# A change to a kernel

A Trainium2 kernel in raw Bass. Each change is traced through the code before it is run; then its result is given, and at the end why.

## The inputs

From the reference program:

~~~python
kernel_name = 'mk_flamingo_gated_d2_seqx_r8_1dc51c'
~~~

The reference program's inputs, by name, type and shape:

~~~text
x: float32 [4, 256, 128]
ctx_1024: float32 [4, 256, 128]
g_xattn: float32 [2]
g_ffn: float32 [2]
L0_xattn_Wq: float32 [128, 128]
L0_xattn_Wk: float32 [128, 128]
L0_xattn_Wv: float32 [128, 128]
L0_xattn_gru_wih: float32 [384, 128]
L0_xattn_gru_whh: float32 [384, 128]
L0_xattn_gru_bih: float32 [384]
L0_xattn_gru_bhh: float32 [384]
L0_xattn_slot_norm_w: float32 [128]
L0_xattn_input_norm_w: float32 [128]
L0_ffn_gate_w: float32 [8, 128]
L0_ffn_We: float32 [8, 128, 128]
L1_xattn_Wq: float32 [128, 64]
L1_xattn_bq: float32 [64]
L1_xattn_Wk: float32 [128, 64]
L1_xattn_bk: float32 [64]
L1_xattn_Wv: float32 [128, 64]
L1_xattn_bv: float32 [64]
L1_xattn_Wo: float32 [1024, 128]
L1_xattn_bo: float32 [128]
L1_ffn_W1: float32 [8, 128, 512]
L1_ffn_b1: float32 [8, 512]
L1_ffn_W2: float32 [8, 512, 128]
L1_ffn_b2: float32 [8, 128]
L1_ffn_Wr: float32 [128, 8]
L1_ffn_br: float32 [8]
~~~

## The kernel

This version passes the check below. Parts that the changes do not touch are left out, as marked.

~~~python
import concourse.bass as bass
from concourse import mybir
from contextlib import ExitStack
def flamingo_gated_two_layer_kernel(
    nc: bass.Bass,
    x_in: bass.AP, ctx_in: bass.AP, g_xattn: bass.AP, g_ffn: bass.AP,
    a0_Wq: bass.AP, a0_Wk: bass.AP, a0_Wv: bass.AP,
    gru_wih: bass.AP, gru_whh: bass.AP, gru_bih: bass.AP, gru_bhh: bass.AP,
    slot_norm_w: bass.AP, input_norm_w: bass.AP,
    f0_gate_w: bass.AP, f0_We: bass.AP,
    a1_Wq: bass.AP, a1_bq: bass.AP, a1_Wk: bass.AP, a1_bk: bass.AP,
    a1_Wv: bass.AP, a1_bv: bass.AP, a1_Wo: bass.AP, a1_bo: bass.AP,
    f1_W1: bass.AP, f1_b1: bass.AP, f1_W2: bass.AP, f1_b2: bass.AP,
    f1_Wr: bass.AP, f1_br: bass.AP,
    out: bass.AP,
):
    f32 = mybir.dt.float32
    f32r = mybir.dt.float32r
    u32 = mybir.dt.uint32
    ALU = mybir.AluOpType
    ACT = mybir.ActivationFunctionType
    AX_X = mybir.AxisListType.X
    B, S, D = x_in.shape
    T = B * S
    P = 128
    NT = T // P
    HT = NT // 2
    HW = HT * P
    BH = B // 2
    MT = S // P
    G3 = 3
    NE = f0_We.shape[0]
    DH = a1_Wq.shape[1]
    NHEAD = a1_Wo.shape[0] // DH
    HID = f1_W1.shape[2]
    NC = HID // P
    ITERS = 3
    SCALE = float(D) ** -0.5
    QSCALE = float(DH) ** -0.5
    RMS_EPS, LN_EPS = 1e-6, 1e-5
    R_BIH, R_BHH, R_SW, R_IW = 0, 3, 6, 7
    NROW_A = 8
    R_BQ, R_BK, R_BV, R_B1 = 0, 1, 2, 3
    R_B2 = R_B1 + NE * NC
    R_GW = R_B2 + NE
    NROW = R_GW + NE
# ... lines 47 to 52 left out
    with ctx:
        def sb(name, shape, dt=f32):
            return ctx.enter_context(nc.sbuf_tensor(name, shape, dt))
        def sem(name):
            return ctx.enter_context(nc.semaphore(name))
# ... lines 58 to 110 left out
        crs = sb("crs", [P, NT])
        slots = sb("slots", [P, T])
        sq = sb("sq", [P, T])
        sn = sb("sn", [P, T])
# ... lines 115 to 119 left out
        E = sb("E", [P, NT, S])
# ... lines 121 to 127 left out
        hn = sb("hn", [P, T])
        zg = sb("zg", [P, T])
        zs = sb("zs", [P, T])
        t1 = sb("t1", [P, T])
        t2 = sb("t2", [P, T])
# ... lines 133 to 138 left out
        vo1 = updT[:, :].rearrange("p (t d) -> p t d", t=NT)
        pT1 = [hn, zg]
        acc = t1
        odd_acc = sb("odd_acc", [P, NT, D])
# ... lines 143 to 168 left out
        NH = 4
# ... lines 170 to 173 left out
        PS = ctx.enter_context(nc.psum_tensor("PS", [P, 8, 512], f32))
        SC = PS[:, 0:4, :].rearrange("p (h b) c -> p h b c", h=2)
        R_, Z_, XN_, HN_ = 4, 5, 6, 7
        gates_dram = nc.dram_tensor("gates_dram", [NE, T], f32, kind="Internal").ap()
# ... lines 178 to 185 left out
        vecT, vec_ready, tg_ready, bias_ready = sem("vecT"), sem("vec_ready"), sem("tg_ready"), sem("bias_ready")
        we0_high, we0_ready, bias_added = sem("we0_high"), sem("we0_ready"), sem("bias_added")
        slotsT_ps, gw_split, xh_ready, xl_ready = (sem(n) for n in ("slotsT_ps", "gw_split", "xh_ready", "xl_ready"))
        mq_ps, mq_ready, wT_ps, wT_ready, gxw_ps, gxw_ready = (sem(n) for n in (
            "mq_ps", "mq_ready", "wT_ps", "wT_ready", "gxw_ps", "gxw_ready"))
        css_ready, cse_ready, crs_ready, pn_ready = sem("css_ready"), sem("cse_ready"), sem("crs_ready"), sem("pn_ready")
        pnT_ps, pnT_ready, kq_ps, kq_ready = sem("pnT_ps"), sem("pnT_ready"), sem("kq_ps"), sem("kq_ready")
        wos_step, gT1_ps, gT1_ready = sem("wos_step"), sem("gT1_ps"), sem("gT1_ready")
        wv1T_ps, wv1T_ready, wvo_ps, wvo_ready = sem("wv1T_ps"), sem("wv1T_ready"), sem("wvo_ps"), sem("wvo_ready")
        ctxT_ps, ctxT_ready, kT1_ps, kT1_ready = sem("ctxT_ps"), sem("ctxT_ready"), sem("kT1_ps"), sem("kT1_ready")
        vo1_ps, vo1_ready, ob_ps, ob_ready = sem("vo1_ps"), sem("vo1_ready"), sem("ob_ps"), sem("ob_ready")
        ln_var = [sem(f"ln_var{k}") for k in range(4)]
        ln_rstd = [sem(f"ln_rstd{k}") for k in range(4)]
        ln_norm = [sem(f"ln_norm{k}") for k in range(4)]
        ln_back = [sem(f"ln_back{k}") for k in range(4)]
        ln_out = [sem(f"ln_out{k}") for k in range(4)]
        slots_ready, sq_ready, ms_ps, mse_ready, rst_ready, rb_ps, sn_ready = (sem(n) for n in (
            "slots_ready", "sq_ready", "ms_ps", "mse_ready", "rst_ready", "rb_ps", "sn_ready"))
        score_ps, max_ready, exp_ready, pv_ready, upd_ps, upd_tok_ready, updT_ps, updT_ready = (sem(n) for n in (
            "score_ps", "max_ready", "exp_ready", "pv_ready", "upd_ps", "upd_tok_ready", "updT_ps", "updT_ready"))
        gr_ps, gn_ps, gz_ps, tr_ready, tz_ready, cand_in, cand_ready = (sem(n) for n in (
            "gr_ps", "gn_ps", "gz_ps", "tr_ready", "tz_ready", "cand_in", "cand_ready"))
        ghn_ps, cand_state = sem("ghn_ps"), sem("cand_state")
        hn_ready, zg_ready, zs_ready = sem("hn_ready"), sem("zg_ready"), sem("zs_ready")
        dve_step, dve_loop = sem("dve_step"), sem("dve_loop")
        lg0_ps, dl_ready, ed_ready, gw0_ready, y0_ps, y0_read, y0_sum = (sem(n) for n in (
            "lg0_ps", "dl_ready", "ed_ready", "gw0_ready", "y0_ps", "y0_read", "y0_sum"))
        q1_ps, q1_ready, s1_ps, max1_ready, exp1_ready, p1_ready, pT1_ps, pT1_ready, o1_ps = (sem(n) for n in (
            "q1_ps", "q1_ready", "s1_ps", "max1_ready", "exp1_ready", "p1_ready", "pT1_ps", "pT1_ready", "o1_ps"))
        gate_sum, lg1_ps, sh_ready, ex_ready, gw1_ready = (sem(n) for n in (
            "gate_sum", "lg1_ps", "sh_ready", "ex_ready", "gw1_ready"))
        w_high, w_ready, w1_ps, hh_ready, gelu_ready, hl_ready, h_used, w1_ready, w2_high, y1_gated, y1_added = (sem(n) for n in (
            "w_high", "w_ready", "w1_ps", "hh_ready", "gelu_ready", "hl_ready", "h_used", "w1_ready", "w2_high", "y1_gated", "y1_added"))
        oT_ps, o_ready = sem("oT_ps"), sem("o_ready")
        block = ctx.enter_context(nc.Block())
        def cols(h):
            return slice(h * HW, (h + 1) * HW)
        def tiles(h):
            return slice(h * HT, (h + 1) * HT)
        def tiled(ap, n=HT):
            return ap.rearrange("p (t d) -> p t d", t=n)
        def row(v):
            return v.rearrange("(a d) -> a d", a=1)
        row_loads_a = [
            (R_BIH, G3, gru_bih.rearrange("(g d) -> g d", d=P)),
            (R_BHH, G3, gru_bhh.rearrange("(g d) -> g d", d=P)),
            (R_SW, 1, row(slot_norm_w)),
# ... lines 233 to 286 left out
        def _(pool):
# ... lines 288 to 292 left out
            pool.wait_ge(id_clear, 1)
            pool.affine_select(out=ident[:, :], in_=ident[:, :], compare_op=ALU.not_equal, fill=1.0,
                               base=0, pattern=[[-1, P]], channel_multiplier=1).then_inc(id_ready, 1)
            pool.iota(iota8[:, :], pattern=[[1, NE]], base=0, channel_multiplier=0,
                      allow_small_or_imprecise_dtypes=True).then_inc(consts, 1)
            pool.wait_ge(consts, 2)
            for h in range(2):
                pool.wait_ge(ln_var[0], h + 1)
                pool.tensor_tensor(rs[:, 0, tiles(h)], ve[:, 0, tiles(h)], neg_half[:, 0:HT],
                                   ALU.pow).then_inc(ln_rstd[0], 1)
            pool.wait_ge(cse_ready, 1)
            pool.tensor_tensor(crs[:, :], cse[:, :], neg_half[:, :], ALU.pow).then_inc(crs_ready, 1)
            def slot_rstd(n, h):
                pool.wait_ge(mse_ready, n)
                pool.tensor_tensor(rst[:, tiles(h)], mse[:, tiles(h)], neg_half[:, 0:HT],
                                   ALU.pow).then_inc(rst_ready, 1)
            slot_rstd(1, 0)
            pool.wait_ge(ld_f0, 32)
            pool.tensor_copy(we0h[:, :, :], we0[:, :, :]).then_inc(we0_high, 1)
            pool.tensor_copy(wrh[:, :], wr1[:, :]).then_inc(we0_high, 1)
            pool.wait_ge(we0_high, 2)
            pool.tensor_tensor(we0l[:, :, :], we0[:, :, :], we0h[:, :, :].bitcast(f32), ALU.subtract).then_inc(we0_ready, 1)
            pool.tensor_tensor(wrl[:, :], wr1[:, :], wrh[:, :].bitcast(f32), ALU.subtract).then_inc(we0_ready, 1)
            def keep_slots(n, h):
                pool.wait_ge(zg_ready, n)
                pool.tensor_tensor(zs[:, cols(h)], zg[:, cols(h)], slots[:, cols(h)], ALU.mult).then_inc(zs_ready, 1)
            def slot_trip(it, first=False):
                if not first:
                    slot_rstd(2 * it + 1, 0)
                slot_rstd(2 * it + 2, 1)
                keep_slots(2 * it + 1, 0)
                keep_slots(2 * it + 2, 1)
            slot_trip(0, True)
            pool.wait_ge(ld_a1, 64)
            n, k = NHEAD, 0
            while n > 1:
                n //= 2
                k += 1
                pool.tensor_tensor(wo1[:, 0:n, :], wo1[:, 0:n, :], wo1[:, n:2 * n, :], ALU.add).then_inc(wos_step, 1)
                pool.wait_ge(wos_step, k)
            with pool.Fori(1, ITERS) as it:
                slot_trip(it)
            def token_rstd(k):
                for h in range(2):
                    pool.wait_ge(ln_var[k], h + 1)
                    pool.tensor_tensor(rs[:, k, tiles(h)], ve[:, k, tiles(h)], neg_half[:, 0:HT],
                                       ALU.pow).then_inc(ln_rstd[k], 1)
            def split_weights(i, s, first):
                pool.wait_ge(ld_ffn[s], 32 * i + 32)
                if not first:
                    pool.wait_ge(w1_ps, NC * (2 * i + s - 1))
                    pool.wait_ge(gelu_ready, NC * (2 * i + s - 1))
                pool.tensor_tensor(w1h[s][:, :], w1r[s][:, :], ones[:, :].to_broadcast([P, HID]), ALU.mult).then_inc(w_high, 1)
                pool.tensor_copy(b1s[s][:, :], vec[:, bass.ds(R_B1 + NC * (2 * i + s), NC)]).then_inc(w_high, 1)
                pool.wait_ge(w_high, 2 * (2 * i + s) + 2)
                pool.tensor_tensor(w1l[s][:, :], w1r[s][:, :], w1h[s][:, :].bitcast(f32), ALU.subtract).then_inc(w1_ready, 1)
                if not first:
                    pool.wait_ge(h_used, NC * (2 * i + s - 1))
                    pool.wait_ge(y1_gated, 2 * (2 * i + s - 1))
                pool.tensor_tensor(w2h[s][:, :, :], w2r[s][:, :, :],
                                   ones[:, :].rearrange("p (a b) -> p a b", a=1).to_broadcast([P, NC, D]), ALU.mult).then_inc(w2_high, 1)
                pool.tensor_copy(b2s[s][:, :], vec[:, bass.ds(R_B2 + 2 * i + s, 1)]).then_inc(w2_high, 1)
                pool.wait_ge(w2_high, 2 * (2 * i + s) + 2)
                pool.tensor_tensor(w2l[s][:, :, :], w2r[s][:, :, :], w2h[s][:, :, :].bitcast(f32), ALU.subtract).then_inc(w_ready, 2)
# ... lines 357 to 367 left out
            with pool.Fori(1, NE // 2) as i:
                for s in range(2):
                    split_weights(i, s, False)
        @block.scalar
        def _(act):
# ... lines 373 to 377 left out
            act.wait_ge(ln_back[0], 1)
            act.activation(slots[:, cols(0)], PS[:, 0, :], ACT.Copy).then_inc(slots_ready, 1)
            act.wait_ge(slots_ready, 1)
            act.activation(sq[:, cols(0)], slots[:, cols(0)], ACT.Square).then_inc(sq_ready, 1)
            act.wait_ge(pnT_ps, 1)
            act.activation(pnT[:, cols(0)], PS[:, 1, :], ACT.Copy).then_inc(pnT_ready, 1)
            act.wait_ge(ln_back[0], 2)
            act.activation(slots[:, cols(1)], PS[:, 2, :], ACT.Copy).then_inc(slots_ready, 1)
            act.wait_ge(pnT_ps, 2)
            act.activation(pnT[:, cols(1)], PS[:, 3, :], ACT.Copy).then_inc(pnT_ready, 1)
# ... lines 388 to 392 left out
            for n, (bank, dst) in enumerate(((Z_, wihT), (XN_, whhT))):
                act.wait_ge(wT_ps, n + 1)
                act.activation(dst[:, :], PS[:, bank, 0:G3 * D], ACT.Copy).then_inc(wT_ready, 1)
            def square_slots(n, h):
                act.wait_ge(slots_ready, n)
                act.activation(sq[:, cols(h)], slots[:, cols(h)], ACT.Square).then_inc(sq_ready, 1)
            def slot_exp(n, h, b):
                act.wait_ge(max_ready, 2 * n - 1 + b)
                for m in range(MT):
                    t = h * HT + b * MT + m
                    last = act.activation(E[:, t, :], SC[:, h, b, m * S:(m + 1) * S],
                                          ACT.Exp, bias=neg_max[:, t:t + 1], accum_out=row_sum[:, t:t + 1])
                last.then_inc(exp_ready, 1)
            def state_candidate(n, h):
                act.wait_ge(ghn_ps, n)
                act.activation(hn[:, cols(h)], PS[:, HN_, :], ACT.Identity, scale=0.5,
                               bias=b_hn[:, 0:1]).then_inc(hn_ready, 1)
            def copy_updates(n, h, b):
                c = slice(h * HW + b * S, h * HW + (b + 1) * S)
                act.wait_ge(updT_ps, 2 * n - 1 + b)
                act.activation(updT[:, c], SC[:, h, b, 0:S], ACT.Copy).then_inc(updT_ready, 1)
            def reset_gate(n, h):
                act.wait_ge(gr_ps, n)
                act.activation(tr[:, cols(h)], PS[:, R_, :], ACT.Tanh, scale=0.5,
                               bias=b_gate[:, 0:1]).then_inc(tr_ready, 1)
            def update_gate(n, h):
                act.wait_ge(gz_ps, n)
                act.activation(tz[:, cols(h)], PS[:, Z_, :], ACT.Tanh, scale=0.5,
                               bias=b_gate[:, 1:2]).then_inc(tz_ready, 1)
                act.wait_ge(tz_ready, n)
                act.activation(zg[:, cols(h)], tz[:, cols(h)], ACT.Copy, scale=0.5, bias=0.5).then_inc(zg_ready, 1)
            def candidate_tanh(n, h):
                act.wait_ge(cand_in, n)
                act.activation(nn[:, cols(h)], t2[:, cols(h)], ACT.Tanh,
                               bias=vec_a[:, R_BIH + 2:R_BIH + 3]).then_inc(cand_ready, 1)
            act.wait_ge(bias_ready, 1)
            def slot_trip(it, first=False):
                a, b = 2 * it + 1, 2 * it + 2
                if not first:
                    square_slots(a, 0)
                    state_candidate(a, 0)
                square_slots(b, 1)
                slot_exp(a, 0, 0)
                slot_exp(a, 0, 1)
                if first:
                    act.wait_ge(gxw_ps, 1)
                    act.activation(gxw[:, :], PS[:, XN_, 0:G3 * D], ACT.Copy,
                                   scale=vec_a[:, R_IW:R_IW + 1]).then_inc(gxw_ready, 1)
                    state_candidate(a, 0)
                state_candidate(b, 1)
                copy_updates(a, 0, 0)
                slot_exp(b, 1, 0)
                copy_updates(a, 0, 1)
                slot_exp(b, 1, 1)
                reset_gate(a, 0)
                update_gate(a, 0)
                copy_updates(b, 1, 0)
                candidate_tanh(a, 0)
                copy_updates(b, 1, 1)
                reset_gate(b, 1)
                update_gate(b, 1)
                candidate_tanh(b, 1)
            slot_trip(0, True)
            with act.Fori(1, ITERS) as it:
                slot_trip(it)
            act.wait_ge(ld_gate, 32)
            act.activation(tg[:, :], g_raw[:, :], ACT.Tanh).then_inc(tg_ready, 1)
            for h in range(2):
                act.wait_ge(ctxT_ps, h + 1)
                act.activation(ctxT[:, cols(h)], PS[:, 4 + h, :], ACT.Copy).then_inc(ctxT_ready, 1)
            act.wait_ge(wv1T_ps, 1)
            act.activation(wv1T[:, :], PS[0:DH, 6, 0:D], ACT.Copy).then_inc(wv1T_ready, 1)
            act.wait_ge(wvo_ps, 1)
            act.activation(wvo[:, :], PS[:, 7, 0:D], ACT.Copy).then_inc(wvo_ready, 1)
            def norm_high(k, h):
                act.wait_ge(ln_back[k], h + 1)
                act.activation(xh[:, cols(h)], PS[:, 2 * h + 1, :], ACT.Copy).then_inc(xh_ready, 1)
            def keys1(h):
                act.wait_ge(kT1_ps, h + 1)
                act.activation(kT1[:, cols(h)], PS[0:DH, 6 + h, :], ACT.Identity,
                               bias=vec[0:DH, R_BK:R_BK + 1]).then_inc(kT1_ready, 1)
            def values1(n, h):
                act.wait_ge(vo1_ps, n)
                act.activation(vo1[:, tiles(h), :], tiled(PS[:, 4 + h, :]), ACT.Copy,
                               scale=tg[:, 1:2]).then_inc(vo1_ready, 1)
# ... lines 478 to 509 left out
            act.activation(q1[:, :, :], q2[:, :, :], ACT.Exp).then_inc(ex_ready, 1)
            def expert_pair(i, first):
                for u in range(2 * NC):
                    s, c = u // NC, u % NC
                    n = 2 * NC * i + u + 1
                    if first and u == 2:
                        act.wait_ge(gT1_ps, 1)
                        act.activation(gT1[:, :], PS[0:NE, 6:8, :].rearrange("p a b -> p (a b)"),
                                       ACT.Copy).then_inc(gT1_ready, 1)
                    act.wait_ge(w1_ps, n)
                    if not (first and u < NH):
                        act.wait_ge(h_used, n - NH)
                    hid = PS[:, 2 * (u % 2):2 * (u % 2) + 2, :].rearrange("p a b -> p (a b)")
# ... lines 523 to 525 left out
            with act.Fori(1, NE // 2) as i:
                expert_pair(i, False)
        @block.vector
        def _(dve):
            steps = [0]
            def link(ins):
                steps[0] += 1
                ins.then_inc(dve_step, 1)
                dve.wait_ge(dve_step, steps[0])
            def ln_stats(k, h):
                for j in range(HT):
                    last = dve.bn_stats(st[:, k, h * HT + j, :], x_tok[:, h * HT + j, :])
                link(last)
                for j in range(HT):
                    last = dve.bn_aggr(mv[:, k, h * HT + j, :], st[:, k, h * HT + j, :])
                link(last)
                dve.tensor_scalar_add(ve[:, k, tiles(h)], mv[:, k, tiles(h), 1], LN_EPS).then_inc(ln_var[k], 1)
            def ln_normalise(k, h):
                dve.wait_ge(ln_rstd[k], h + 1)
                for j in range(HT):
                    t = h * HT + j
                    last = dve.tensor_scalar(xn_tok[:, t, :], x_tok[:, t, :], mv[:, k, t, 0:1], rs[:, k, t:t + 1],
                                             ALU.subtract, ALU.mult)
                last.then_inc(ln_norm[k], 1)
            def norm_low(k, h, n):
                dve.wait_ge(xh_ready, n)
                dve.tensor_tensor(xl[:, cols(h)], PS[:, 2 * h + 1, :], xh[:, cols(h)].bitcast(f32),
                                  ALU.subtract).then_inc(xl_ready, 1)
# ... lines 554 to 557 left out
            dve.wait_ge(css_ready, 1)
            dve.tensor_scalar(cse[:, :], css[:, :], 1.0 / D, RMS_EPS, ALU.mult, ALU.add).then_inc(cse_ready, 1)
            ln_normalise(0, 1)
            dve.wait_ge(vecA_ps, 1)
            dve.tensor_copy(vec_a[:, :], PS[:, HN_, 0:NROW_A]).then_inc(vecA_ready, 1)
            dve.wait_ge(vecA_ready, 1)
            dve.wait_ge(mq_ps, 1)
            dve.tensor_scalar(mq[:, :], PS[:, R_, 0:D], vec_a[:, R_IW:R_IW + 1], SCALE,
                              ALU.mult, ALU.mult).then_inc(mq_ready, 1)
            dve.wait_ge(crs_ready, 1)
            for h in range(2):
                dve.tensor_tensor(pn_tok[:, tiles(h), :], c_tok[:, tiles(h), :],
                                  crs[:, tiles(h)].rearrange("p (t a) -> p t a", a=1).to_broadcast([P, HT, D]),
                                  ALU.mult).then_inc(pn_ready, 1)
            link(dve.tensor_tensor(b_sum[:, :], vec_a[:, R_BIH:R_BIH + 2], vec_a[:, R_BHH:R_BHH + 2], ALU.add))
            dve.tensor_scalar_mul(b_hn[:, :], vec_a[:, R_BHH + 2:R_BHH + 3], 0.5)
            dve.tensor_scalar_mul(b_gate[:, :], b_sum[:, :], 0.5).then_inc(bias_ready, 1)
            def slot_ms(n, h):
                dve.wait_ge(ms_ps, n)
                dve.tensor_scalar_add(mse[:, tiles(h)], SC[:, h, 0, 0:HT], RMS_EPS).then_inc(mse_ready, 1)
            def slot_norm(n, h):
                dve.wait_ge(rb_ps, n)
                dve.tensor_tensor(sn[:, cols(h)], SC[:, h, 1, :], slots[:, cols(h)], ALU.mult).then_inc(sn_ready, 1)
            slot_ms(1, 0)
            slot_norm(1, 0)
            LOOP_STEPS = 2 * 7
            def slot_trip(it, first=False):
                k = [0]
                def loop_link(ins):
                    k[0] += 1
                    ins.then_inc(dve_loop, 1)
                    dve.wait_ge(dve_loop, LOOP_STEPS * it + k[0])
                def batch(h, b):
                    return slice(h * HT + b * MT, h * HT + (b + 1) * MT)
                def slot_max(n, h, b):
                    dve.wait_ge(score_ps, 2 * n - 1 + b)
                    dve.tensor_reduce(neg_max[:, batch(h, b)], SC[:, h, b, :].rearrange("p (m k) -> p m k", m=MT),
                                      AX_X, ALU.max, negate=True).then_inc(max_ready, 1)
                def slot_values(n, h, b):
                    t = batch(h, b)
                    dve.wait_ge(exp_ready, 2 * n - 1 + b)
                    loop_link(dve.reciprocal(row_inv[:, t], row_sum[:, t]))
                    inv = row_inv[:, t].rearrange("p (t a) -> p t a", a=1)
                    dve.tensor_copy(pv[:, t, D:D + 1], inv)
                    dve.tensor_tensor(pv[:, t, 0:D], pn_tok[:, t, :], inv.to_broadcast([P, MT, D]),
                                      ALU.mult).then_inc(pv_ready, 1)
                def scale_updates(n, h, b):
                    t = batch(h, b)
                    dve.wait_ge(upd_ps, 2 * n - 1 + b)
                    u = SC[:, h, b, 0:MT * (D + 1)].rearrange("p (t c) -> p t c", c=D + 1)
                    loop_link(dve.tensor_scalar_add(su[:, t].rearrange("p (t a) -> p t a", a=1), u[:, :, D:D + 1], RMS_EPS))
                    loop_link(dve.reciprocal(siv[:, t], su[:, t]))
                    dve.tensor_tensor(upd_tok[:, t, :], u[:, :, 0:D],
                                      siv[:, t].rearrange("p (t a) -> p t a", a=1).to_broadcast([P, MT, D]),
                                      ALU.mult).then_inc(upd_tok_ready, 1)
                def candidate_state(n, h):
                    c = cols(h)
                    dve.wait_ge(tr_ready, n)
                    dve.wait_ge(hn_ready, n)
                    ins = dve.scalar_tensor_tensor(t1[:, c], tr[:, c], 1.0, hn[:, c], ALU.add, ALU.mult)
                    ins.then_inc(cand_state, 1)
                def candidate(n, h):
                    c = cols(h)
                    dve.wait_ge(gn_ps, n)
                    dve.wait_ge(cand_state, n)
                    dve.tensor_tensor(t2[:, c], PS[:, XN_, :], t1[:, c], ALU.add).then_inc(cand_in, 1)
                def new_slots(n, h):
                    c = cols(h)
                    dve.wait_ge(cand_ready, n)
                    dve.wait_ge(zs_ready, n)
                    loop_link(dve.scalar_tensor_tensor(t1[:, c], zg[:, c], 1.0, nn[:, c], ALU.subtract, ALU.mult))
                    dve.tensor_tensor(slots[:, c], zs[:, c], t1[:, c], ALU.subtract).then_inc(slots_ready, 1)
                a, b = 2 * it + 1, 2 * it + 2
                if not first:
                    slot_ms(a, 0)
                    slot_norm(a, 0)
                slot_max(a, 0, 0)
                slot_max(a, 0, 1)
                slot_values(a, 0, 0)
                slot_ms(b, 1)
                slot_values(a, 0, 1)
                slot_norm(b, 1)
                scale_updates(a, 0, 0)
                scale_updates(a, 0, 1)
                slot_max(b, 1, 0)
                slot_max(b, 1, 1)
                slot_values(b, 1, 0)
                slot_values(b, 1, 1)
                candidate_state(a, 0)
                scale_updates(b, 1, 0)
                scale_updates(b, 1, 1)
                candidate(a, 0)
                new_slots(a, 0)
                candidate_state(b, 1)
                candidate(b, 1)
                new_slots(b, 1)
                assert k[0] == LOOP_STEPS
            slot_trip(0, True)
            with dve.Fori(1, ITERS) as it:
                slot_trip(it)
            dve.wait_ge(tg_ready, 1)
            for h in range(2):
                dve.wait_ge(slotsT_ps, h + 1)
                link(dve.scalar_tensor_tensor(x_tok[:, tiles(h), :], tiled(PS[:, 2 * h, :]), tg[:, 0:1],
                                              x_tok[:, tiles(h), :], ALU.mult, ALU.add))
                ln_stats(1, h)
            dve.wait_ge(vecT, 1)
            dve.tensor_copy(vec[:, :], PS[:, 7, 0:NROW]).then_inc(vec_ready, 1)
            ln_normalise(1, 0)
            ln_normalise(1, 1)
            dve.wait_ge(vec_ready, 1)
            link(dve.tensor_copy(gwh[:, :], vec[:, R_GW:R_GW + NE]))
            dve.tensor_scalar_mul(bq_s[:, :], vec[0:DH, R_BQ:R_BQ + 1], QSCALE)
            dve.tensor_tensor(gwl[:, :], vec[:, R_GW:R_GW + NE], gwh[:, :].bitcast(f32), ALU.subtract).then_inc(gw_split, 1)
            norm_low(1, 0, 1)
            norm_low(1, 1, 2)
            dve.wait_ge(ob_ps, 1)
            dve.wait_ge(ld_bc, 32)
            link(dve.tensor_tensor(bias_row[:, :], PS[:, 4, 0:D], bo_bc[:, :], ALU.add))
            dve.tensor_scalar(out_bias[:, :], bias_row[:, :], tg[:, 1:2], None, ALU.mult).then_inc(ob_ready, 1)
            def per_tile(ap, h):
                return ap[:, tiles(h)].rearrange("p (t a) -> p t a", a=1).to_broadcast([P, HT, NE])
            iota_t = iota8[:, :].rearrange("p (a e) -> p a e", a=1).to_broadcast([P, HT, NE])
            for h in range(2):
# ... lines 682 to 696 left out
                link(dve.reciprocal(wa[:, t], den[:, t]))
                link(dve.tensor_scalar(wag[:, t], wa[:, t], tg[:, 2:3], None, ALU.mult))
                link(dve.tensor_tensor(wbg[:, t], ed[:, t], wag[:, t], ALU.mult))
                dve.tensor_tensor(q1[:, t, :], q1[:, t, :], per_tile(wag, h), ALU.mult)
                link(dve.tensor_tensor(q2[:, t, :], q2[:, t, :], per_tile(wbg, h), ALU.mult))
                dve.tensor_tensor(gw0[:, t, :], q1[:, t, :], q2[:, t, :], ALU.add).then_inc(gw0_ready, 1)
            k = 0
            for t in range(NT):
                dve.wait_ge(y0_ps, t + 1)
                bank = 4 + 2 * (t % 2)
                for e in range(NE):
                    y = PS[:, bank + e // HT, (e % HT) * D:(e % HT + 1) * D]
                    w = gw0[:, t, e:e + 1]
                    if e == 1:
                        last = dve.tensor_scalar(odd_acc[:, t, :], y, w, None, ALU.mult)
                    else:
                        if e > 1:
                            dve.wait_ge(y0_sum, k - 1)
                        a = odd_acc if e % 2 else x_tok
                        last = dve.scalar_tensor_tensor(a[:, t, :], y, w, a[:, t, :], ALU.mult, ALU.add)
                    last.then_inc(y0_sum, 1)
                    k += 1
# ... lines 719 to 729 left out
            for h in range(2):
                dve.wait_ge(exp1_ready, h + 1)
                link(dve.reciprocal(row_inv[:, tiles(h)], row_sum[:, tiles(h)]))
                for j in range(HT):
                    t = h * HT + j
                    last = dve.tensor_scalar(E[:, t, :], E[:, t, :], row_inv[:, t:t + 1], None, ALU.mult)
                last.then_inc(p1_ready, 1)
            dve.wait_ge(bias_added, 1)
# ... lines 738 to 755 left out
            dve.wait_ge(ex_ready, 1)
            link(dve.tensor_tensor(q1[:, :, :], q1[:, :, :], gw1[:, :, :], ALU.mult))
            link(dve.reduce_sum(den[:, :], q1[:, :, :], AX_X))
            link(dve.reciprocal(wa[:, :], den[:, :]))
            link(dve.tensor_scalar(wag[:, :], wa[:, :], tg[:, 3:4], None, ALU.mult))
            dve.tensor_tensor(gw1[:, :, :], q1[:, :, :],
                              wag[:, :].rearrange("p (t a) -> p t a", a=1).to_broadcast([P, NT, NE]),
                              ALU.mult).then_inc(gw1_ready, 1)
            def gate_output(n, s, h, first=False):
                y = PS[:, 4 + 2 * s + h, :]
                dst = acc if first else ygated
                dve.scalar_tensor_tensor(dst[:, cols(h)], y, b2s[s][:, 0:1], wbc[s][:, cols(h)],
                                         ALU.add, ALU.mult).then_inc(y1_gated, 1)
                if not first:
                    dve.wait_ge(y1_gated, 2 * n - 1 + h)
                    dve.tensor_tensor(acc[:, cols(h)], acc[:, cols(h)], ygated[:, cols(h)],
                                      ALU.add).then_inc(y1_added, 1)
            def expert_pair(i, first):
                for u in range(2 * NC):
                    s, c = u // NC, u % NC
                    n = 2 * NC * i + u + 1
                    dve.wait_ge(gelu_ready, n)
                    dve.tensor_tensor(hl[u % NH][:, :], PS[:, 2 * (u % 2):2 * (u % 2) + 2, :].rearrange("p a b -> p (a b)"),
                                      hh[u % NH][:, :].bitcast(f32), ALU.subtract).then_inc(hl_ready, 1)
                    if c in (1, 2) and not (first and s == 0):
                        if c == 1:
                            dve.wait_ge(h_used, NC * (2 * i + s))
                            dve.wait_ge(ld_gates[1 - s], 16 * i + 16 * s)
                        gate_output(2 * i + s, 1 - s, c - 1, first)
            expert_pair(0, True)
            with dve.Fori(1, NE // 2) as i:
                expert_pair(i, False)
            dve.wait_ge(h_used, NC * NE)
            dve.wait_ge(ld_gates[1], 16 * (NE // 2))
# ... lines 790 to 796 left out
        def _(pe):
            def transposes(bank, src, h):
                for j in range(HT):
                    last = pe.transpose(bank[:, j * P:(j + 1) * P], src(h * HT + j), ident[:, :])
                return last
# ... lines 802 to 806 left out
            def slots_to_columns(h):
                pe.wait_ge(ln_norm[0], h + 1)
                transposes(PS[:, 2 * h, :], lambda t: xn_tok[:, t, :], h).then_inc(ln_back[0], 1)
            def context_to_columns(h):
                pe.wait_ge(pn_ready, h + 1)
                transposes(PS[:, 2 * h + 1, :], lambda t: pn_tok[:, t, :], h).then_inc(pnT_ps, 1)
            def slot_keys(h, bank):
                pe.wait_ge(mq_ready, 1)
                pe.wait_ge(pnT_ready, h + 1)
                pe.matmul(PS[:, bank, :], mq[:, :], pnT[:, cols(h)], start=True, stop=True).then_inc(kq_ps, 1)
            def gru_transposes(bank, w):
                for g in range(G3):
                    last = pe.transpose(PS[:, bank, g * D:(g + 1) * D], w[:, g, :], ident[:, :])
                last.then_inc(wT_ps, 1)
            def slot_ms(n, h):
                pe.wait_ge(sq_ready, n)
                for j in range(HT):
                    t = h * HT + j
                    last = pe.matmul(SC[:, h, 0, j:j + 1], sq[:, t * P:(t + 1) * P], inv_d[:, :], start=True, stop=True)
                last.then_inc(ms_ps, 1)
            def slot_rstd_rows(n, h):
                pe.wait_ge(rst_ready, n)
                for j in range(HT):
                    t = h * HT + j
                    last = pe.transpose(SC[:, h, 1, j * P:(j + 1) * P], rst[:, t:t + 1].to_broadcast([P, P]), ident[:, :])
                last.then_inc(rb_ps, 1)
# ... lines 833 to 835 left out
            context_to_columns(0)
            slot_ms(1, 0)
            slot_keys(0, HN_)
            context_to_columns(1)
# ... lines 840 to 845 left out
            def slot_scores(n, h, b):
                pe.wait_ge(sn_ready, n)
                for m in range(MT):
                    t = h * HT + b * MT + m
                    last = pe.matmul(SC[:, h, b, m * S:(m + 1) * S], kqT[:, t * P:(t + 1) * P],
                                     sn[:, h * HW + b * S:h * HW + (b + 1) * S], start=True, stop=True)
                last.then_inc(score_ps, 1)
            def slot_updates(n, h, b):
                pe.wait_ge(pv_ready, 2 * n - 1 + b)
                for kt in range(MT):
                    for m in range(MT):
                        t = h * HT + b * MT + m
                        last = pe.matmul(SC[:, h, b, kt * (D + 1):(kt + 1) * (D + 1)],
                                         E[:, t, kt * P:(kt + 1) * P], pv[:, t, :],
                                         start=(m == 0), stop=(m == MT - 1))
                last.then_inc(upd_ps, 1)
            def updates_to_columns(n, h, b):
                pe.wait_ge(upd_tok_ready, 2 * n - 1 + b)
                for m in range(MT):
                    last = pe.transpose(SC[:, h, b, m * P:(m + 1) * P], upd_tok[:, h * HT + b * MT + m, :], ident[:, :])
                last.then_inc(updT_ps, 1)
            def state_reset(n, h):
                pe.wait_ge(slots_ready, n)
                if not (isinstance(n, int) and n == 1):
                    pe.wait_ge(tr_ready, n - 1)
                pe.matmul(PS[:, R_, :], whhT[:, 0:D], slots[:, cols(h)], start=True, stop=False)
            def state_update(n, h):
                pe.wait_ge(slots_ready, n)
                if not (isinstance(n, int) and n == 1):
                    pe.wait_ge(tz_ready, n - 1)
                pe.matmul(PS[:, Z_, :], whhT[:, D:2 * D], slots[:, cols(h)], start=True, stop=False)
            def state_candidate(n, h):
                pe.wait_ge(slots_ready, n)
                if not (isinstance(n, int) and n == 1):
                    pe.wait_ge(hn_ready, n - 1)
                pe.matmul(PS[:, HN_, :], whhT[:, 2 * D:3 * D], slots[:, cols(h)], start=True, stop=True).then_inc(ghn_ps, 1)
            def update_reset(n, h):
                pe.wait_ge(updT_ready, 2 * n)
                pe.matmul(PS[:, R_, :], gxw[:, 0:D], updT[:, cols(h)], start=False, stop=True).then_inc(gr_ps, 1)
            def update_update(n, h):
                pe.matmul(PS[:, Z_, :], gxw[:, D:2 * D], updT[:, cols(h)], start=False, stop=True).then_inc(gz_ps, 1)
            def update_candidate(n, h):
                if not (isinstance(n, int) and n == 1):
                    pe.wait_ge(cand_in, n - 1)
                pe.matmul(PS[:, XN_, :], gxw[:, 2 * D:3 * D], updT[:, cols(h)], start=True, stop=True).then_inc(gn_ps, 1)
            def slot_trip(it, first=False):
                a, b = 2 * it + 1, 2 * it + 2
                if not first:
                    slot_ms(a, 0)
                    state_candidate(a, 0)
                    state_update(a, 0)
                    slot_rstd_rows(a, 0)
                    state_reset(a, 0)
                else:
                    pe.wait_ge(kq_ready, 1)
                slot_scores(a, 0, 0)
                slot_scores(a, 0, 1)
                slot_ms(b, 1)
                if first:
                    pe.wait_ge(kq_ready, 2)
                    pe.wait_ge(wT_ready, 2)
                    pe.wait_ge(ld_wv0, 16)
                    pe.matmul(PS[:, XN_, 0:G3 * D], wv0[:, :], wihT[:, :], start=True, stop=True).then_inc(gxw_ps, 1)
                    state_candidate(a, 0)
                    state_update(a, 0)
                    state_reset(a, 0)
                slot_rstd_rows(b, 1)
                state_candidate(b, 1)
                slot_updates(a, 0, 0)
                slot_updates(a, 0, 1)
                slot_scores(b, 1, 0)
                updates_to_columns(a, 0, 0)
                slot_scores(b, 1, 1)
                updates_to_columns(a, 0, 1)
                if first:
                    pe.wait_ge(gxw_ready, 1)
                update_reset(a, 0)
                slot_updates(b, 1, 0)
                update_update(a, 0)
                slot_updates(b, 1, 1)
                update_candidate(a, 0)
                updates_to_columns(b, 1, 0)
                state_reset(b, 1)
                updates_to_columns(b, 1, 1)
                state_update(b, 1)
                update_reset(b, 1)
                update_update(b, 1)
                update_candidate(b, 1)
            slot_trip(0, True)
            with pe.Fori(1, ITERS) as it:
                slot_trip(it)
            for h in range(2):
                pe.wait_ge(slots_ready, 2 * ITERS + h + 1)
                transposes(PS[:, 2 * h, :], lambda t: slots[:, t * P:(t + 1) * P], h).then_inc(slotsT_ps, 1)
            pe.wait_ge(ld_rows, 16 * len(row_loads))
            pe.transpose(PS[:, 7, 0:NROW], rows[:, :], ident[0:NROW, 0:NROW]).then_inc(vecT, 1)
            transposes(PS[:, 4, :], lambda t: c_tok[:, t, :], 0).then_inc(ctxT_ps, 1)
            transposes(PS[:, 5, :], lambda t: c_tok[:, t, :], 1).then_inc(ctxT_ps, 1)
            pe.wait_ge(ld_a1, 64)
            pe.transpose(PS[0:DH, 6, 0:D], wv1[:, :], ident[:, :]).then_inc(wv1T_ps, 1)
            pe.wait_ge(vec_ready, 1)
            pe.wait_ge(wv1T_ready, 1)
            pe.wait_ge(wos_step, 4)
            pe.matmul(PS[:, 7, 0:D], wv1T[:, :], wo1[:, 0, :], start=True, stop=True).then_inc(wvo_ps, 1)
            pe.matmul(PS[0:DH, 6, :], wk1[:, :], ctxT[:, cols(0)], start=True, stop=True).then_inc(kT1_ps, 1)
            pe.matmul(PS[:, 4, 0:D], vec[0:DH, R_BV:R_BV + 1].to_broadcast([DH, P]), wo1[:, 0, :],
                      start=True, stop=True).then_inc(ob_ps, 1)
            def tokens_to_columns(k, h):
                pe.wait_ge(ln_norm[k], h + 1)
                transposes(PS[:, 2 * h + 1, :], lambda t: xn_tok[:, t, :], h).then_inc(ln_back[k], 1)
            def exact_product(bank, x_parts, w_parts):
                (xhi, xlo), (whi, wlo) = x_parts, w_parts
                pe.matmul(bank, xhi, whi, start=True, stop=False)
                pe.matmul(bank, xhi, wlo, start=False, stop=False)
                return pe.matmul(bank, xlo, whi, start=False, stop=True)
            tokens_to_columns(1, 0)
            pe.wait_ge(wvo_ready, 1)
# ... lines 963 to 982 left out
            for t in range(NT):
                c = slice(t * P, (t + 1) * P)
                bank = 4 + 2 * (t % 2)
                if t >= 2:
                    pe.wait_ge(y0_read, t - 1)
                for x, w, start, stop in ((xh, we0h, True, False), (xh, we0l, False, False), (xl, we0h, False, True)):
                    for g in range(2):
                        last = pe.matmul(PS[:, bank + g, :], x[:, c], w[:, g * HT:(g + 1) * HT, :].rearrange("p e m -> p (e m)"),
# ... lines 991 to 1023 left out
            def router_logits():
                pe.wait_ge(xl_ready, 4)
                for t in range(NT):
                    c = slice(t * P, (t + 1) * P)
                    last = exact_product(PS[:, 4, t * NE:(t + 1) * NE], (xh[:, c], xl[:, c]), (wrh[:, :], wrl[:, :]))
                last.then_inc(lg1_ps, 1)
            def gate_columns():
                pe.wait_ge(gw1_ready, 1)
                for t in range(NT):
                    last = pe.transpose(PS[0:NE, 6 + t // HT, (t % HT) * P:(t % HT + 1) * P], gw1[:, t, :], ident[:, :])
                last.then_inc(gT1_ps, 1)
            def up(i, u):
                s, c = (u // NC) % 2, u % NC
                k = slice(c * P, (c + 1) * P)
                if c == 0:
                    pe.wait_ge(w1_ready, 2 * i + u // NC + 1)
                if not (isinstance(i, int) and 2 * NC * i + u < 2):
                    pe.wait_ge(hl_ready, 2 * NC * i + u - 1)
                for w, x, start, stop in ((w1h, xh, True, False), (w1h, xl, False, False), (w1l, xh, False, True)):
                    for h in range(2):
                        last = pe.matmul(PS[:, 2 * (u % 2) + h, :], w[s][:, k], x[:, cols(h)], start=start, stop=stop)
                last.then_inc(w1_ps, 1)
            def down(i, u):
                s, c = u // NC, u % NC
                pe.wait_ge(hl_ready, 2 * NC * i + u + 1)
                if c == 0:
# ... lines 1050 to 1053 left out
                    else:
                        pe.wait_ge(y1_gated, 4 * i + 2 * s - 2)
                for w, x, start, stop in ((w2h, hh, c == 0, False), (w2h, hl, False, False), (w2l, hh, False, c == NC - 1)):
                    for h in range(2):
                        last = pe.matmul(PS[:, 4 + 2 * s + h, :], w[s][:, c, :], x[u % NH][:, cols(h)],
                                         start=start, stop=stop)
                last.then_inc(h_used, 1)
            LAG = 2
            def expert_pair(i, last_pair):
                for u in range(2 * NC):
                    if u + LAG < 2 * NC or not last_pair:
                        up(i, u + LAG)
                    down(i, u)
# ... lines 1067 to 1071 left out
            pe.wait_ge(sh_ready, 1)
            expert_pair(0, False)
            with pe.Fori(1, NE // 2 - 1) as i:
                expert_pair(i, False)
            expert_pair(NE // 2 - 1, True)
            for h in range(2):
                pe.wait_ge(y1_added, 2 * (NE - 1) - 1 + h)
                transposes(PS[:, h, :], lambda t: acc[:, t * P:(t + 1) * P], h).then_inc(oT_ps, 1)
_INS = ["x", "ctx_1024", "g_xattn", "g_ffn", "L0_xattn_Wq", "L0_xattn_Wk", "L0_xattn_Wv",
# ... lines 1081 to 1085 left out
def kernel(**inputs):
# ... lines 1087 to 1089 left out
    from concourse.bass_utils import run_bass_kernel_spmd as _run
    nc = _bacc.Bacc("TRN2", target_bir_lowering=False, num_devices=1)
    arrays, args = {}, []
    for name in _INS:
        a = _np.ascontiguousarray(inputs[name])
        arrays[f"in_{name}"] = a
        args.append(nc.dram_tensor(f"in_{name}", a.shape, _mybir.dt.from_np(a.dtype), kind="ExternalInput").ap())
    shape = arrays["in_x"].shape
    args.append(nc.dram_tensor("out_x", shape, _mybir.dt.float32, kind="ExternalOutput").ap())
# ... lines 1099 to 1102 left out
~~~

## The check

Each version is built for the chip and then run in the instruction-level simulator with its race detector on. The run must end, and the outputs must be finite and agree with the reference within bounds. A version can fail by a data race, a semaphore race, a deadlock, NaN or inf, wrong values, a read of memory that it has not written, or a refusal by the build. The simulator fills memory that was never written with NaN and refuses most reads of bytes that still belong to an earlier tile. The race detector takes semaphore waits and drains, with what follows from them, as order. Queue order serves between TensorE's matmuls and transposes, except in the row-tile case below; on another engine it does not order a compute instruction's write after an earlier compute instruction's read, whatever the distance. It also counts as data races, when nothing orders them, two engines on one PSUM bank and 32-partition quadrant, reads included; two matmuls from different row tiles of one tiling mode into one bank and quadrant; and two Pool instructions in which different Q7 cores both read or both write the same 16 partitions, the cores being counted from each operand's start partition. A wait on an engine's compute instruction covers its earlier compute instructions. Most reads of SBUF or PSUM bytes last written under another tensor's name are refused, padding included.

## Change 1, to the kernel above

~~~diff
--- before.py
+++ after.py
@@ -206,7 +206,7 @@
         gr_ps, gn_ps, gz_ps, tr_ready, tz_ready, cand_in, cand_ready = (sem(n) for n in (
             "gr_ps", "gn_ps", "gz_ps", "tr_ready", "tz_ready", "cand_in", "cand_ready"))
         ghn_ps, cand_state = sem("ghn_ps"), sem("cand_state")
-        hn_ready, zg_ready, zs_ready = sem("hn_ready"), sem("zg_ready"), sem("zs_ready")
+        hn_ready, zg_ready = sem("hn_ready"), sem("zg_ready")
         dve_step, dve_loop = sem("dve_step"), sem("dve_loop")
         lg0_ps, dl_ready, ed_ready, gw0_ready, y0_ps, y0_read, y0_sum = (sem(n) for n in (
             "lg0_ps", "dl_ready", "ed_ready", "gw0_ready", "y0_ps", "y0_read", "y0_sum"))
@@ -313,16 +313,10 @@
             pool.wait_ge(we0_high, 2)
             pool.tensor_tensor(we0l[:, :, :], we0[:, :, :], we0h[:, :, :].bitcast(f32), ALU.subtract).then_inc(we0_ready, 1)
             pool.tensor_tensor(wrl[:, :], wr1[:, :], wrh[:, :].bitcast(f32), ALU.subtract).then_inc(we0_ready, 1)
-            def keep_slots(n, h):
-                pool.wait_ge(zg_ready, n)
-                pool.tensor_tensor(zs[:, cols(h)], zg[:, cols(h)], slots[:, cols(h)], ALU.mult).then_inc(zs_ready, 1)
-            def slot_trip(it, first=False):
-                if not first:
-                    slot_rstd(2 * it + 1, 0)
+            def slot_trip(it):
                 slot_rstd(2 * it + 2, 1)
-                keep_slots(2 * it + 1, 0)
-                keep_slots(2 * it + 2, 1)
-            slot_trip(0, True)
+                slot_rstd(2 * it + 3, 0)
+            slot_rstd(2, 1)
             pool.wait_ge(ld_a1, 64)
             n, k = NHEAD, 0
             while n > 1:
@@ -330,6 +324,7 @@
                 k += 1
                 pool.tensor_tensor(wo1[:, 0:n, :], wo1[:, 0:n, :], wo1[:, n:2 * n, :], ALU.add).then_inc(wos_step, 1)
                 pool.wait_ge(wos_step, k)
+            slot_rstd(3, 0)
             with pool.Fori(1, ITERS) as it:
                 slot_trip(it)
             def token_rstd(k):
@@ -429,7 +424,6 @@
             def slot_trip(it, first=False):
                 a, b = 2 * it + 1, 2 * it + 2
                 if not first:
-                    square_slots(a, 0)
                     state_candidate(a, 0)
                 square_slots(b, 1)
                 slot_exp(a, 0, 0)
@@ -450,6 +444,7 @@
                 candidate_tanh(a, 0)
                 copy_updates(b, 1, 1)
                 reset_gate(b, 1)
+                square_slots(a + 2, 0)
                 update_gate(b, 1)
                 candidate_tanh(b, 1)
             slot_trip(0, True)
@@ -580,7 +575,7 @@
                 dve.tensor_tensor(sn[:, cols(h)], SC[:, h, 1, :], slots[:, cols(h)], ALU.mult).then_inc(sn_ready, 1)
             slot_ms(1, 0)
             slot_norm(1, 0)
-            LOOP_STEPS = 2 * 7
+            LOOP_STEPS = 2 * 8
             def slot_trip(it, first=False):
                 k = [0]
                 def loop_link(ins):
@@ -621,15 +616,17 @@
                     dve.wait_ge(gn_ps, n)
                     dve.wait_ge(cand_state, n)
                     dve.tensor_tensor(t2[:, c], PS[:, XN_, :], t1[:, c], ALU.add).then_inc(cand_in, 1)
+                def keep_slots(n, h):
+                    c = cols(h)
+                    dve.wait_ge(zg_ready, n)
+                    loop_link(dve.tensor_tensor(zs[:, c], zg[:, c], slots[:, c], ALU.mult))
                 def new_slots(n, h):
                     c = cols(h)
                     dve.wait_ge(cand_ready, n)
-                    dve.wait_ge(zs_ready, n)
                     loop_link(dve.scalar_tensor_tensor(t1[:, c], zg[:, c], 1.0, nn[:, c], ALU.subtract, ALU.mult))
                     dve.tensor_tensor(slots[:, c], zs[:, c], t1[:, c], ALU.subtract).then_inc(slots_ready, 1)
                 a, b = 2 * it + 1, 2 * it + 2
                 if not first:
-                    slot_ms(a, 0)
                     slot_norm(a, 0)
                 slot_max(a, 0, 0)
                 slot_max(a, 0, 1)
@@ -647,9 +644,12 @@
                 scale_updates(b, 1, 0)
                 scale_updates(b, 1, 1)
                 candidate(a, 0)
+                keep_slots(a, 0)
                 new_slots(a, 0)
                 candidate_state(b, 1)
                 candidate(b, 1)
+                slot_ms(a + 2, 0)
+                keep_slots(b, 1)
                 new_slots(b, 1)
                 assert k[0] == LOOP_STEPS
             slot_trip(0, True)
@@ -891,7 +891,6 @@
             def slot_trip(it, first=False):
                 a, b = 2 * it + 1, 2 * it + 2
                 if not first:
-                    slot_ms(a, 0)
                     state_candidate(a, 0)
                     state_update(a, 0)
                     slot_rstd_rows(a, 0)
@@ -931,6 +930,7 @@
                 update_reset(b, 1)
                 update_update(b, 1)
                 update_candidate(b, 1)
+                slot_ms(a + 2, 0)
             slot_trip(0, True)
             with pe.Fori(1, ITERS) as it:
                 slot_trip(it)
~~~

### Trace

1. Hunks in diff order.
   - Semaphores: `zs_ready` is dropped.
   - Pool: `keep_slots` leaves; `slot_rstd` is now (1,0), (2,1), the `wo1` tree, (3,0), then per loop trip (2it+2,1), (2it+3,0). Touches `mse`, `rst`, `mse_ready`, `rst_ready`.
   - Scalar: `square_slots(a, 0)` leaves the trip head; `square_slots(a + 2, 0)` goes between `reset_gate(b, 1)` and `update_gate(b, 1)`. Touches `sq`, `slots`, `sq_ready`.
   - Vector: `LOOP_STEPS` 14 to 16; `keep_slots` added (`zs`, `zg`, `slots`); `slot_ms(a, 0)` leaves the head; `slot_ms(a + 2, 0)` goes after `candidate(b, 1)`. Reads PSUM bank 0.
   - Tensor: `slot_ms(a, 0)` leaves the head; `slot_ms(a + 2, 0)` ends the trip. Writes PSUM bank 0.

2. Does the step count still match? Links per trip: four `slot_values` give 4, four `scale_updates` give 8, two `new_slots` give 2, two `keep_slots` give 2. The sum is 16, as `LOOP_STEPS = 2 * 8`. Trip 0 ends `dve_loop` at 16 and trip 1 waits from 16*1+1. The assert and the waits agree.

3. Do the numbered chains match? `sq_ready`: the preamble gives 1; trip 0 gives 2 and 3; trip 1 gives 4 and 5; trip 2 gives 6 and 7. Tensor's `slot_ms` waits for 1, then 2, 3, 4, 5, 6, 7, and Vector's waits on `ms_ps` run the same way. `mse_ready` reaches 7. Pool serves 1, 2, 3 before the loop, then 4, 5 and 6, 7. Tensor asks `rst_ready` for 3 at the head of trip 1 and 5 at the head of trip 2, both supplied. The seventh set has no consumer in a later trip, so it is surplus work, not a missing increment.

4. Can the new order deadlock? In trip 0, `square_slots(3, 0)` waits `slots_ready` 3, given by `new_slots(1, 0)`. That needs `cand_ready` 1 and `zg_ready` 1, both issued earlier on Scalar. Vector then needs `tr_ready` 2, from `reset_gate(2, 1)`, ahead of the square. Tensor's `update_candidate(2, 1)` needs `cand_in` 1, already given. Tensor's `slot_ms(3, 0)` needs `sq_ready` 3, and Vector's `slot_ms(3, 0)` needs `ms_ps` 3. After that `keep_slots(2, 1)` needs `zg_ready` 2, whose producer needs `gz_ps` 2, issued before Tensor's `slot_ms`. No cycle. Pool's `slot_rstd(3, 0)` behind `ld_a1` holds nothing that this load is shown to need; the issuing lines are left out.

5. Is `zs` safe on Vector? `keep_slots` writes `zs`, and `loop_link` waits before `new_slots` reads it; the same wait covers the read of `slots` before `slots` is overwritten. The Trainium skill's VectorE page says the pipeline drain does not make a same-engine read after write safe, so a wait or an explicit drain is needed, and this link gives the wait. For the write after the previous trip's read: `new_slots(1, 0)` raises `slots_ready` to 3, Scalar squares, Tensor runs `slot_ms(3, 0)`, and Vector waits `ms_ps` 3, well before `keep_slots(3, 0)`. Half 1 goes the same way: `slots_ready` 4, `sq_ready` 4, `ms_ps` 4. The operands are SBUF tensors starting at partition 0. Closed.

6. Are `sq`, `mse` and `rst` rewritten too early? `sq[cols(0)]` was read by Tensor's `slot_ms(1, 0)`; Vector waited for it through `ms_ps`, and `slots_ready` 3 passes that order to Scalar. `mse` half 0 is rewritten by Vector after `rst_ready` reached Tensor's `slot_rstd_rows` and came back as `rb_ps`. `rst` half 0 is rewritten by Pool only after `mse_ready` 3, behind Tensor's later work. Closed.

7. Does the early `slot_ms` hit bank 0 while others use it, within the loop? `SC = PS[:, 0:4, :]` with `h=2` makes `SC[:, 0, 0, :]` bank 0. Its last reader in the trip is Scalar's `copy_updates(a, 0, 0)`; `update_reset(a, 0)` waits `updT_ready` for `2 * n`, earlier on Tensor. The write is ordered. Vector then reads bank 0 after `ms_ps`. The next Tensor write into bank 0 is `slot_scores(3, 0, 0)`, which waits `sn_ready` 3; `slot_norm(3, 0)` comes after `slot_ms(3, 0)` on Vector, and a wait on a later instruction covers the earlier ones. Closed between trips 0 and 1, and between 1 and 2.

8. What follows the last trip, where no `slot_scores` comes next? Trip 2 has a=5, b=6. Tensor ends with `slot_ms(7, 0)`: it waits `sq_ready` 7, writes `SC[:, 0, 0, j:j + 1]`, j=0..3, in bank 0, and raises `ms_ps` to 7. Its next lines are `pe.wait_ge(slots_ready, 2 * ITERS + h + 1)`, value 7 for h=0, and `transposes(PS[:, 2 * h, :], ...)`, which writes all of bank 0.

9. Does `slots_ready` 7 cover Vector's read of bank 0? On Vector the trip-2 order is `new_slots(5, 0)` (raising `slots_ready` to 7), `candidate_state(6, 1)`, `candidate(6, 1)`, `slot_ms(7, 0)`, `keep_slots(6, 1)`, `new_slots(6, 1)` (8). The read `SC[:, h, 0, 0:HT]` lies after the increment to 7 and before the one to 8. The wait for 7 is even already met when `slot_ms(7, 0)` starts on Tensor, since `sq_ready` 7 required it. So after the matmuls Tensor goes straight to the transposes.

10. Is there another wait between? `slotsT_ps` is raised by the transposes and orders only later Vector work. The wait for 8 stands in front of the h=1 transposes into bank 2, after the bank 0 writes. `mse_ready` 7 goes to Pool and `rst_ready` 7 is not awaited by Tensor before these writes. Nothing printed orders Vector's read against the h=0 transposes. They overwrite columns 0 to 3 as well, and the Trainium skill's PSUM page says that a TensorE write with a VectorE read in one bank and quadrant raises a collision and is not arbitrated.

11. Before the change Vector had no `slot_ms(7, 0)`; the last use of bank 0 was `copy_updates(5, 0, 0)`, covered by `updT_ready`. The peeled-forward copy of the next trip's work thus adds an access that the loop exit does not order.

12. Weighing. Counts, deadlock and `zs` close. The unordered pair in step 10 is there on every schedule: Tensor's h=0 transposes into bank 0 against Vector's read in `slot_ms(7, 0)`. The surplus `mse` and `rst` values feed nothing printed, so the values at fault would matter less than the race. The forecast is a data race on PSUM bank 0 straight after the last slot trip.

Verdict before the run: it fails with a data race (chance of passing: 4 in 100).

### Result

The version failed with a data race.

~~~text
PsumBankConflict: PSUM bank conflict (core 0): DVE READ(PS) and the earlier PE WRITE(PS) both use PSUM bank 0, partitions 0-31, and nothing orders them: the earlier instruction is PE instruction #215 and engine DVE is only synchronized with PE instructions through #211.
Prior Instruction I-1629 :  PE Matmult out=[dt.float32@PS_set+384:[[4096, 128], [1, 128]]] in=[dt.float32@ident_set:[[128, 128], [1, 128]], dt.float32@slots_set+384:[[1024, 128], [1, 128]]] start_tensor_calc=True stop_tensor_calc=True is_transpose=True tile_size=(128, 128) tile_position=(0, 0)  update:S[slotsT_ps]++1
Current Instruction I-872 : DVE TensorScalarPtr wait:S[ms_ps]>=R[DVE_tmp_869] out=[dt.float32@mse_set:[[8, 128], [1, 4]]] in=[dt.float32@PS_set:[[4096, 128], [1, 4]], 0.000001] op0=AluOpType.add reverse0=False op1=AluOpType.bypass reverse1=False apply_transpose=False is_tensor_scalar_addr=False is_scalar_tensor_tensor=False is_tensor_tensor_scan=False negate_second_output=False  update:S[mse_ready]++1
~~~

## Trying a fix

Steps 8 to 10 found it: PE instruction #215, I-1629, is the fourth h=0 transpose, and I-872 is Vector's slot_ms(7, 0), ordered only through #211. Tensor needs that read's completion before bank 0; mse_ready 7 signals exactly it. Bank 2 follows on Tensor.

~~~diff
--- before.py
+++ after.py
@@ -935,4 +935,5 @@
             with pe.Fori(1, ITERS) as it:
                 slot_trip(it)
+            pe.wait_ge(mse_ready, 2 * ITERS + 1)
             for h in range(2):
                 pe.wait_ge(slots_ready, 2 * ITERS + h + 1)
~~~

mse_ready counts 1 from the preamble and 2 in each of three trips, so 7 is its final value and belongs to the offending read. Vector reaches that read with ms_ps 7, already issued by Tensor, so the new wait closes no cycle. The remaining risk is a second fault: the surplus square writes sq and the surplus rstd writes rst after the last trip, and left-out lines might reuse those bytes. A pass is likely. Chance of passing: 90 in 100.

The patched version passed the check.

The run confirms that the wait for `mse_ready` 7 orders the reported pair, and shows neither a deadlock nor a second fault in the simulator; the patched version was not run on a chip. It cures the fault. The next trip's `slot_ms` stays at the trip end, and the h=0 transposes now start only after Vector's read, and so after `candidate(6, 1)`, which stands before that read on Vector. The forecast's doubt about `sq` and `rst` was a guess at left-out lines; the surplus writes of both are issued within the last trip, not after it.

## Why change 1 failed

The deciding rule is the check's bank rule, which agrees with the PSUM page of the Trainium skill: a TensorE write and a VectorE read in one bank and quadrant may not overlap. That page says that the hardware does not arbitrate, raises `PSUM_COLLISION` and can return wrong data, so a chip run in which they overlap ends in error (not run). Before the change, `updT_ready` covered the bank's last use.

The trace in hindsight. The verdict was right, by the true cause, and steps 8 to 10 decided it. Recounted: 16 links per trip; `sq_ready`, `ms_ps` and `mse_ready` ending at 7; `slots_ready` 7 from `new_slots(5, 0)`; these hold. Step 12 is loose where it says that the surplus `mse` feeds nothing printed, since Pool's `slot_rstd(7, 0)` reads it. Its "on every schedule" holds for the missing order; actual overlap on a chip depends on timing. Step 4 leaned on unprinted lines for the `ld_a1` load. The patched version, which adds only the wait, passed, so the simulator bears out the trace on deadlock and `zs`.

To carry over. When a loop is changed to start the next trip's work at the end of each trip, trace the last trip's surplus access against the code after the loop: the waits that ordered it inside the loop may have no counterpart there.
